# A change to a kernel

A Trainium2 kernel in Tile. Each change is traced through the code before it is run; then its result is given, and at the end why.

## The inputs

From the reference program:

~~~python
kernel_name = 'mk_gnn_resnorm_d1_gnn_r8_2c994b'
~~~

The reference program's inputs, by name, type and shape:

~~~text
x: float32 [6250, 64]
src: int32 [206250]
dst: int32 [206250]
edge_attr_64: float32 [206250, 64]
L0_gnn_u: float32 [1, 16]
L0_gnn_W1a: float32 [128, 128]
L0_gnn_b1a: float32 [128]
L0_gnn_W1b: float32 [64, 128]
L0_gnn_b1b: float32 [64]
L0_gnn_W2a: float32 [128, 128]
L0_gnn_b2a: float32 [128]
L0_gnn_W2b: float32 [64, 128]
L0_gnn_b2b: float32 [64]
L0_gnn_Wr: float32 [64, 128]
L0_gnn_br: float32 [64]
~~~

## The kernel

This version passes the check below. Parts that the changes do not touch are left out, as marked.

~~~python
import math
from contextlib import ExitStack
import concourse.bass as bass
import concourse.tile as tile
from concourse import mybir
from concourse._compat import with_exitstack
from concourse.masks import make_identity
F32 = mybir.dt.float32
F32R = mybir.dt.float32r
BF16 = mybir.dt.bfloat16
I32 = mybir.dt.int32
U16 = mybir.dt.uint16
# ... lines 13 to 15 left out
DRAM = bass.MemoryType.DRAM
P = 128
EPS = 1e-5
GRP = 52
SUB = 4
RUNS = 4
RED = 8
# ... lines 23 to 41 left out
):
    nc = tc.nc
    N, D = x.shape
    H = w1aT.shape[1]
    E = src.shape[0]
    NT = E // P
    NB = N // P + 1
    assert E % P == 0 and N % P != 0 and 2 * D == P and H == P
    NS = -(-(NT + NB) // (RUNS * RED)) * RUNS * RED
    RUN = NS // RUNS
    NPAD = NS - NT
    W = D + 2
    const = ctx.enter_context(tc.tile_pool(name="const", bufs=1))
    dram = ctx.enter_context(tc.tile_pool(name="dram", bufs=1, space=DRAM))
    rows = dram.tile([P * NS, W], F32, name="rows")
    sums = dram.tile([P * NS, D + 1], F32, name="sums")
# ... lines 58 to 71 left out
    before = const.tile([P, P], F32, name="before")
    nc.vector.tensor_scalar(before, diff_i, 0.0, None, op0=ALU.is_gt)
# ... lines 74 to 81 left out
    padrow = const.tile([P, W], F32, name="padrow")
    nc.vector.memset(padrow, 0.0)
    nc.vector.memset(padrow[:, D + 1 : D + 2], -1.0)
    eps = const.tile([P, 1], F32, name="eps")
    nc.vector.memset(eps, EPS)
    def load(ap, name):
        t = const.tile(list(ap.shape), F32, name=name)
        nc.scalar.dma_start(t, ap)
        return t
    def column(ap, name):
        t = const.tile([ap.shape[0], 1], F32, name=name)
        nc.scalar.dma_start(t, ap.rearrange("(p o) -> p o", o=1))
        return t
    def row(ap, name):
        t = const.tile([P, ap.shape[0]], F32, name=name)
        nc.scalar.dma_start(t, bass.AP(tensor=ap.tensor, offset=ap.offset, ap=[[0, P], [1, ap.shape[0]]]))
# ... lines 98 to 105 left out
    assert NT % GRP == 0 and GRP % SUB == 0
# ... lines 107 to 137 left out
    with tc.tile_pool(name="sort", bufs=1) as sp, tc.tile_pool(name="sort_ps", bufs=1, space=PSUM) as spp:
# ... lines 139 to 174 left out
        nc.vector.scalar_tensor_tensor(pads, tiles, float(P), total, op0=ALU.mult, op1=ALU.subtract)
# ... lines 176 to 190 left out
        for r in range(RUNS - 1):
            end = float((r + 1) * RUN - 1)
# ... lines 193 to 203 left out
    with (
        tc.tile_pool(name="slot", bufs=2) as slp,
        tc.tile_pool(name="slot1", bufs=1) as slp1,
        tc.tile_pool(name="orow", bufs=2) as op,
        tc.tile_pool(name="ew", bufs=3) as ew,
        tc.tile_pool(name="eps", bufs=2, space=PSUM) as eps_p,
    ):
# ... lines 211 to 213 left out
        def slots(c0, c1):
            n = c1 - c0
# ... lines 216 to 218 left out
            for b in range(NB):
                mask = slp.tile([P, n], U16, name="mask", padded_shape=[P, CH * GRP])
                nc.vector.tensor_scalar(mask, hi[:, c0:c1], float(b), None, op0=ALU.is_equal)
# ... lines 222 to 233 left out
            to_rows(rowidx[:, c0:c1], slot_i, n, slp1)
        def scatter(idx, data):
            s = nc.gpsimd.indirect_dma_start(
                out=rows,
# ... lines 238 to 243 left out
        def edges(g):
            msg = msgs.pop(g)
            orow = op.tile([P, GRP, W], F32, name="orow")
            nc.scalar.copy(orow[:, :, D:], aux[:, g * GRP : (g + 1) * GRP, :])
            for k0 in range(0, GRP, SUB):
# ... lines 249 to 260 left out
                nc.vector.tensor_add(
                    orow[:, k0 : k0 + SUB, :D], p2, b1b_t[:, None, :].to_broadcast([P, SUB, D])
# ... lines 263 to 280 left out
        for j in range(NPAD):
            scatter(padidx[:, j : j + 1], padrow)
# ... lines 283 to 285 left out
    np_ = ctx.enter_context(tc.tile_pool(name="node", bufs=1))
# ... lines 287 to 292 left out
    rows_v = rows.rearrange("(p r t) f -> p r t f", p=P, r=RUNS)
    sums_v = sums.rearrange("(p r t) f -> p r t f", p=P, r=RUNS)
    with (
        tc.tile_pool(name="rd", bufs=3) as rp,
        tc.tile_pool(name="rd_ps", bufs=6, space=PSUM) as rpp,
    ):
        was = None
        for t0 in range(0, RUN, RED):
            rt = rp.tile([P, RUNS, RED, W], F32, name="rt")
            nc.sync.dma_start(rt, rows_v[:, :, t0 : t0 + RED, :])
            oh = rp.tile([P, RUNS, RED, P], F32, name="oh")
            nc.vector.tensor_tensor(
                oh.rearrange("p r t n -> p (r t) n"),
                iota[:, None, :].to_broadcast([P, RUNS * RED, P]),
                rt.rearrange("p r t f -> p (r t) f")[:, :, D + 1 :].to_broadcast([P, RUNS * RED, P]),
# ... lines 308 to 310 left out
            for j in range(RED):
                ps = rpp.tile([P, RUNS, D + 1], F32, name="sum_ps")
                for r in range(RUNS):
                    nc.tensor.matmul(ps[:, r, :], oh[:, r, j, :], rt[:, r, j, : D + 1], start=True, stop=True)
                if was is None:
                    nc.vector.tensor_copy(acc[:, :, j, :], ps)
                else:
                    for r in range(RUNS):
                        t = r * RUN + t0 + j
# ... lines 320 to 326 left out
    with (
        tc.tile_pool(name="node1", bufs=1) as n1,
        tc.tile_pool(name="nw", bufs=3) as nw,
        tc.tile_pool(name="nw_ps", bufs=2, space=PSUM) as nps,
    ):
# ... lines 332 to 338 left out
        for r in range(RUNS - 1):
            part = n1.tile([P, NB, D + 1], F32, name="part")
            nc.vector.tensor_tensor(
                part,
                ends_at[:, r : r + 1, :].to_broadcast([P, NB, D + 1]),
                cross[:, r, :, None].to_broadcast([P, NB, D + 1]),
# ... lines 345 to 348 left out
        nc.vector.tensor_add(xb, zin[:, :, :D], br_t[:, None, :].to_broadcast([P, NB, D]))
# ... lines 350 to 352 left out
        for b0 in range(0, NB, SUB):
# ... lines 354 to 357 left out
            nc.vector.tensor_tensor(
                zin[:, bs, D:], agg[:, bs, :D], rc[:, bs, None].to_broadcast([P, n, D]), op=ALU.mult
# ... lines 360 to 379 left out
            st = nw.tile([P, SUB, 6], F32, name="st")
            for j in range(n):
                nc.vector.bn_stats(st[:, j, :], y[:, b0 + j, :])
                nc.vector.bn_aggr(mv[:, b0 + j, :], st[:, j, :])
# ... lines 384 to 386 left out
        for b in range(NB):
            nc.vector.tensor_scalar(
                y[:, b, :], y[:, b, :], mv[:, b, 0:1], rstd[:, b : b + 1], op0=ALU.subtract, op1=ALU.mult
            )
        nc.sync.dma_start(out[: NF * P].rearrange("(b p) f -> p b f", p=P), y[:, :NF, :])
        nc.sync.dma_start(out[NF * P :], y[:REM, NF, :])
NG = 13
WIN = 60
STEP = 43
EPOCHS = (114, 8, 2)
# ... lines 397 to 403 stand in the diff
SUMS, TILES = 3, 12
SEG = 9
PRE, AHEAD_FROM, EVERY = 9, 10, 2
RATES = {0: 55, 2: 18, 3: 10}
RING = 8
ROWS, EDGES, READS = 4, 4, 9
SPREAD = 4.8
EARLY = 30
# ... lines 412 to 420 stand in the diff
SORTED = 512
PACED = range(PRE, 123)
SIDES, ENATS, CHUNK = 2, 2, 2
ON_ACT = 1
NODES = 8
BANK = 512
def order_of(ngr):
    return [i * STEP % ngr for i in range(ngr)]
@with_exitstack
def fast_path(
# ... lines 431 to 453 left out
):
    nc = tc.nc
    D, N = xT.shape
    H = w1aT.shape[1]
    NT = srcT.shape[1]
    E = NT * P
    NB = N // P + 1
    NGR = NT // NG
    REM = N - (NB - 1) * P
    NE = len(EPOCHS)
    W = H + 2
    BLK = NG
    HALF = -(-NB // 2)
    COLS = BLK + 1
    T = COLS + 1
    FIXED = NB * SLOTS
    MAIN = WHOLE * SLOTS
    MID = FIXED - MAIN
    JT = JOINS * JOIN
    assert MAIN == RUN * (P - 2) and JOINS * MID == P - 2 and FIXED + SPARE <= SORTED and JOINS * SPARE == P
    WIDE = D + WIN
    order = order_of(NGR)
    assert NT % NG == 0 and NGR == sum(EPOCHS) and HEAD % BLK == 0 and sorted(order) == list(range(NGR))
    class Epoch:
        pass
    class Step:
        def __init__(self, epoch, at, lo, hi, last=False):
            self.epoch, self.at, self.lo, self.hi, self.last = epoch, at, lo, hi, last
    def joined(k):
        if not JOIN_FROM <= k < JOIN_TO:
            return 0
        return JOINS
# ... lines 486 to 491 left out
    def past_slots(nodes):
        mean = JOIN * P * nodes * (1 / N - 1 / E)
        at, first, second = math.exp(-mean), 0.0, 0.0
        for i in range(8 * SLOTS):
            more = max(0, i - SLOTS)
            first, second = first + more * at, second + more * more * at
            at *= mean / (i + 1)
        return first, second - first * first
    join_at = [sum(joined(j) for j in range(k)) for k in range(NGR + 1)]
    NJOIN = join_at[-1]
    def by_bin(of_bin, of_rest):
        return [of_bin] * (NB - 1) + [of_rest]
# ... lines 504 to 514 left out
    def own_of(b, nodes, k, lo, hi_):
        g = order[k]
        return max(
            0, min((g + hi_ / BLK) * N / NGR, b * P + nodes) - max((g + lo / BLK) * N / NGR, b * P)
        )
    epochs, at_blk = [], 0
    for e, n in enumerate(EPOCHS):
# ... lines 522 to 534 left out
        ep_.low = by_bin(low_of(0, n, ep_.first), low_of(NB - 1, n, ep_.first))
        ep_.steps, lo = [], by_bin(0, 0)
        for t in FULL[e]:
            at = next(k for k in range(n) if low_of(0, k, ep_.first) >= t)
            hi_ = by_bin(t, low_of(NB - 1, at, ep_.first))
            ep_.steps.append(Step(ep_, ep_.first + at, lo, hi_))
            lo = hi_
        assert all(a <= b for a, b in zip(lo, ep_.low))
        ep_.full = [*ep_.steps]
        if e == 0:
            mid = [(a + c) // 2 for a, c in zip(lo, ep_.cap)]
            ep_.steps.append(Step(ep_, ep_.end, lo, mid, True))
            lo = mid
        ep_.steps.append(Step(ep_, ep_.end, lo, ep_.cap, True))
        epochs.append(ep_)
    steps = [st for ep_ in epochs for st in ep_.steps]
# ... lines 551 to 562 stand in the diff
    const = ctx.enter_context(tc.tile_pool(name="fconst", bufs=1))
    dram = ctx.enter_context(tc.tile_pool(name="fdram", bufs=1, space=DRAM))
# ... lines 565 to 572 stand in the diff
    xrs = dram.tile([P, NB, D], F32, name="xrs")
    by_edge = ctx.enter_context(ExitStack())
    ep = by_edge.enter_context(tc.tile_pool(name="fedge", bufs=1))
    base_i = const.tile([1, NGR], I32, name="base_i")
    nc.sync.dma_start(base_i, first.rearrange("(o g) -> o g", o=1))
    rt_all = ep.tile([P, READS, RD * W], F32, name="rt")
    rts = [rt_all[:, i, :].rearrange("p (t f) -> p t f", f=W) for i in range(READS)]
    def lent(i, n):
        return rt_all.rearrange("p i f -> p (i f)")[:, i : i + n]
    src_i = lent(0, NT).bitcast(I32)
    nc.sync.dma_start(src_i[:, :HEAD], srcT[:, :HEAD])
    near_i = const.tile([P, NEAR], I32, name="near_i")
    nc.sync.dma_start(near_i[D:WIDE, :], first[:NEAR].rearrange("(o g) -> o g", o=1).to_broadcast([WIN, NEAR]))
    def load(ap, name):
        t = const.tile(list(ap.shape), F32, name=name)
        nc.sync.dma_start(t, ap)
        return t
    def column(ap, name):
        t = const.tile([ap.shape[0], 1], F32, name=name)
        nc.sync.dma_start(t, ap.rearrange("(p o) -> p o", o=1))
        return t
    w1x_t = const.tile([D + 1, H], F32, name="w1x_t")
# ... lines 595 to 597 left out
    mvs = const.tile([P, MV, W + 1], F32, name="mv")
    nc.vector.memset(mvs, 0.0)
    nc.scalar.dma_start(mvs[:D, :, :H], w1aT[D:, None, :].to_broadcast([D, MV, H]))
# ... lines 601 to 622 left out
    lo, hi = lohi[:, 0], lohi[:, 1]
    rowidx = ep.tile([P, RING * COLS], I32, name="rowidx")
    def bins(c0, c1):
        tmp_i = lent(NT, NT)[:, c0:c1].bitcast(I32)
        blks = slice(c0 // BLK, c1 // BLK)
        of = tmp_i.rearrange("p (k t) -> p k t", t=BLK)
        nc.vector.tensor_scalar(tmp_i, src_i[:, c0:c1], 7, None, op0=ALU.arith_shift_right)
        nc.vector.tensor_copy(hi[:, blks, :BLK], of)
        nc.vector.tensor_scalar(tmp_i, src_i[:, c0:c1], P - 1, None, op0=ALU.bitwise_and)
        nc.scalar.copy(lo[:, blks, :BLK], of)
    ident = const.tile([P, P], F32, name="ident")
    make_identity(nc, ident)
    nc.vector.tensor_copy(mvs[:, :, H:], ident[:, None, WIDE : WIDE + 3].to_broadcast([P, MV, 3]))
    nc.vector.tensor_tensor(mvs[:, :, W], mvs[:, :, W], mvs[:, :, H], op=ALU.add)
    padrow = const.tile([P, PADT * W], F32, name="padrow")
    nc.gpsimd.memset(padrow, 0.0)
    eps = const.tile([P, 1], F32, name="eps")
    nc.gpsimd.memset(eps, EPS)
    part = const.tile([P, NB, H + 1], F32, name="part")
    with (
        tc.tile_pool(name="orow", bufs=1) as op,
        tc.tile_pool(name="oh", bufs=3) as ohp,
        tc.tile_pool(name="slotp", bufs=1, space=PSUM) as slpp,
        tc.tile_pool(name="hps", bufs=1, space=PSUM) as hpp,
    ):
        class Places:
            def __init__(self, n):
                self.free = [hpp.tile([P, BANK], F32, name=f"h_ps{i}") for i in range(n)]
            def tile(self, shape, dtype, name, hold=False):
                place = self.free.pop(0)
                if not hold:
                    self.free.append(place)
                if len(shape) == 2:
                    return place[:, : shape[1]]
                return place[:, : shape[1] * shape[2]].rearrange("p (a b) -> p a b", b=shape[2])
            def kept(self, shape):
                return self.free[0], self.tile(shape, F32, "h_ps", hold=True)
        hp = Places(5)
        by_slot = ctx.enter_context(ExitStack())
        rp = by_slot.enter_context(tc.tile_pool(name="rhs", bufs=1))
        slp = by_slot.enter_context(tc.tile_pool(name="slot", bufs=2))
        slp1 = by_slot.enter_context(tc.tile_pool(name="slot1", bufs=1))
        slm = by_slot.enter_context(tc.tile_pool(name="joinp", bufs=4))
        orows = [op.tile([P, BLK, W], F32, name=f"orow{i}") for i in range(ROWS)]
        for r in orows:
            nc.gpsimd.memset(r[:, :, H], 1.0)
        sorts = [op.tile([P, JOINS * RUN + 1, W], F32, name=f"sorted{i}") for i in range(2)]
        overs = [op.tile([P, W + 1], F32, name=f"over{i}") for i in range(OVERS)]
# ... lines 671 to 673 left out
        class Top:
# ... lines 675 to 677 left out
            def tile(self, shape, dtype, name):
                return self.pool.tile(shape, dtype, name=name)
        def join_top():
# ... lines 681 to 685 left out
            t.rjs = [t.tile([P, JOINS * (FIXED + SPARE)], F32, f"rj{i}") for i in range(2)]
# ... lines 687 to 693 left out
        def last_top():
            top.held.close()
            t = Top("late")
            t.x = [t.tile([P, SUMS * P], F32, f"x_late{i}") for i in range(NODES)]
            t.xr = [t.tile([P, SUMS, D], F32, f"xr{i}") for i in range(NODES)]
# ... lines 699 to 714 left out
        def load_x(c):
            b0 = c * TILES
            n = min(TILES, NB - b0)
            have = min(N, (b0 + n) * P) - b0 * P
            x_of[c] = ohp.tile([P, TILES, P], F32, name="oh")
            x = x_of[c].rearrange("p b q -> p (b q)")
            if have < n * P:
                nc.vector.memset(x[:D, have : n * P], 0.0)
            nc.sync.dma_start(x_of[c][D : D + 1, :n, :], ones[:1, None, :].to_broadcast([1, n, P]))
            nc.sync.dma_start(x[:D, :have], xT[:, b0 * P : b0 * P + have])
        def load_nodes(i):
            if i < len(last_groups):
                b0, nb = bins_in(last_groups[i])
                nc.sync.dma_start(top.x[i % NODES][:, : nb * P], nqs[:, b0 * P : (b0 + nb) * P])
                nc.sync.dma_start(top.xr[i % NODES][:, :nb, :], xrs[:, b0 : b0 + nb, :])
        dst_j = lent(NT + HEAD, NGR * JT).bitcast(I32)
        base_j = lent(NT + HEAD + NGR * JT, NGR).bitcast(I32)
        assert HEAD + NGR * (JT + 1) <= NT
        def load_places():
            nc.sync.dma_start(dst_j, dstJ)
            nc.sync.dma_start(base_j, first.rearrange("(o g) -> o g", o=1).to_broadcast([P, NGR]))
        def joined_places():
            at_j = hp.tile([P, NGR], F32, name="h_ps")
            nc.vector.tensor_scalar(at_j, base_j, float(N - WIN), None, op0=ALU.min)
            nc.vector.tensor_tensor(
                rel_j, dst_j.rearrange("p (k t) -> p k t", t=JT), at_j[:, :, None].to_broadcast([P, NGR, JT]),
                op=ALU.subtract,
            )
# ... lines 743 to 750 left out
        def y_rows(c):
            b_hi = min(NB, (c + 1) * TILES)
            for b0 in range(c * TILES, b_hi, SUB):
                n = min(SUB, b_hi - b0)
                ps = hp.tile([P, SUB, H], F32, name="h_ps")
                for j in range(n):
                    b = b0 + j
                    nc.tensor.matmul(
                        ps[:, j, :], x_of[c][: D + 1, b - c * TILES, :], w1x_t, start=True, stop=True
                    )
                nc.scalar.copy(part[:, b0 : b0 + n, :H], ps[:, :n, :])
                if b0 + n == NB or (b0 + n) % (4 * SUB) == 0:
                    c0 = b0 // (4 * SUB) * (4 * SUB)
                    nc.scalar.dma_start(yv[:, c0 : b0 + n, :], part[:, c0 : b0 + n, :H])
        steady = slpp.tile([P, 512], F32, name="ramp")
        ramp = steady[:, : P // 2].bitcast(BF16)
# ... lines 767 to 796 left out
        state = {"rt": 0, "bad": 3}
# ... lines 798 to 802 left out
        assert RAMP + 2 + HALF * T + JT + NEAR + HALF <= BANK
        NQB = 2 * HALF
        assert NB == NQB - 1
# ... lines 806 to 813 left out
        NBAD = 15 + 5 * NE + 2 * sum(map(len, FULL))
        bad = const.tile([P, NBAD], F32, name="bad")
        nc.vector.memset(bad, 0.0)
        codes = [const.tile([P, SORTED], F32, name=f"codes{i}") for i in range(JOINS)]
        def join_consts():
            for i, c in enumerate(codes):
                mid, main, past_ = c[:, :MID], c[:, MID : FIXED], c[:, FIXED : FIXED + SPARE]
                if i > 0:
                    past_, main, mid = c[:, :SPARE], c[:, SPARE : SPARE + MAIN], c[:, SPARE + MAIN : FIXED + SPARE]
                nc.vector.memset(c[:, FIXED + SPARE :], -1.0)
                main = main.rearrange("p (r a b) -> p a r b", a=PARTS, r=RUN)
                mid = mid.rearrange("p (a b r) -> p a r b", a=PARTS, r=RUN)
                for a in range(PARTS):
                    for of, b0, n in ((main, 0, WHOLE), (mid, WHOLE, NB - WHOLE)):
                        for r in range(RUN):
                            nc.vector.tensor_scalar(
                                of[:, a, r], ramp[:, b0 : b0 + n], 64.0, BIG + a * RUN + r, op0=ALU.mult, op1=ALU.add
                            )
                nc.vector.tensor_scalar(past_, ramp[:, :SPARE], 2.0, 2 * BIG, op0=ALU.mult, op1=ALU.add)
        def wrong(tot, tiles, sign, pool):
            for b0, b1 in ((0, NB - 1), (NB - 1, NB)):
                assert len(set(tiles[b0:b1])) == 1
# ... lines 836 to 842 left out
        for ep_ in epochs:
            ep_.room = const.tile([P, NB], F32, name=f"room{ep_.name}{ep_.first}")
            runs = [b for b in range(NB) if b == 0 or ep_.cap[b] != ep_.cap[b - 1]]
            for b0, b1 in zip(runs, [*runs[1:], NB]):
# ... lines 847 to 854 left out
        def tiles_of(lo, hi_):
            t0 = lo
            while t0 < hi_:
                n = -(-(hi_ - t0) // -(-(hi_ - t0) // RD))
# ... lines 859 to 861 left out
        def bins_of(k):
            ep_ = epoch_of[k]
            j0, n = JOIN * joined(k), counted(k)
            oh = ohs.pop(k)
# ... lines 866 to 869 left out
            by_bin = oh.rearrange("p (b t) -> p b t", t=t)
            if j0:
                g = joined(k)
                joh = johs[k] = slp.tile([P, JOIN, g, NQB], BF16, name="joh", padded_shape=[P, JOIN, JOINS, NQB])
                nc.vector.tensor_tensor(
                    joh,
                    ramp[:, None, None, :NQB].to_broadcast([P, JOIN, g, NQB]),
                    hi[:, k, :j0].rearrange("p (j t) -> p t j", t=JOIN)[:, :, :, None].to_broadcast([P, JOIN, g, NQB]),
                    op=ALU.is_equal,
                )
            nc.vector.tensor_tensor(
                by_bin[:, :, 1:],
                bin_ramp[:, :, None].to_broadcast([P, 2 * HALF, n]),
                hi[:, k : k + 1, j0 : j0 + n].to_broadcast([P, 2 * HALF, n]),
                op=ALU.is_equal,
            )
            nc.vector.tensor_tensor_scan(had, on[:, : 2 * HALF * t], oh, 0.0, op0=ALU.mult, op1=ALU.add)
            oh, had = (v.rearrange("p (b t) -> p b t", t=t) for v in (oh, had))
            hads[k] = had
            return oh, had
        johs = {}
        ohs = {}
        def carried(k):
            t = counted(k) + 1
            oh = ohs[k] = slp.tile([P, 2 * HALF * t], BF16, name="bins", padded_shape=[P, 2 * HALF * T])
            by_bin = oh.rearrange("p (b t) -> p b t", t=t)
            if k == epoch_of[k].first:
                nc.vector.memset(by_bin[:, :, 0], 0.0)
            elif k < JOIN_FROM:
                nc.vector.tensor_tensor(
                    by_bin[:, :, 0], hads[k - 1][:, :, BLK], ramp[:, 1:2].to_broadcast([P, 2 * HALF]), op=ALU.mult
                )
            else:
                nc.scalar.copy(by_bin[:, :, 0], hads[k - 1][:, :, counted(k - 1)])
# ... lines 904 to 910 left out
        def counts_of(k, oh, had):
            for i, v in enumerate(places(k)):
                b = slice(i * v.shape[1], (i + 1) * v.shape[1])
                nc.tensor.matmul(v, less_ones, had[:, b, :], start=True, stop=False)
                nc.tensor.matmul(v[:, :, : counted(k)], less_before, oh[:, b, 1:], start=False, stop=True)
        def join_ranks(k):
            g = joined(k)
            v, oh = ranks(k), johs[k]
            nc.tensor.matmul(v, before_w, oh, start=True, stop=False)
            for t in range(1, JOIN):
                nc.tensor.matmul(v[:, t:], one_w, oh[:, : JOIN - t], start=False, stop=t == JOIN - 1)
# ... lines 922 to 924 left out
        def join_places(k):
# ... lines 926 to 928 left out
            at = slm.tile([P, JT], F32, name="z_at")[:, :n]
            nc.vector.tensor_reduce(at.rearrange("p (j t) -> p j t", t=JOIN), v, axis=mybir.AxisListType.X, op=ALU.max)
            more = slm.tile([P, JOIN, JOINS], BF16, name="z_more")
            nc.vector.tensor_scalar(
                more.rearrange("p t j -> p j t"), at.rearrange("p (j t) -> p j t", t=JOIN), BIG + SLOTS - 0.5, 2.0,
                op0=ALU.is_gt, op1=ALU.mult,
            )
            nc.vector.scalar_tensor_tensor(at, hi[:, k, :n], 64.0, at, op0=ALU.mult, op1=ALU.add)
            placed[k] = at, more
# ... lines 938 to 943 left out
        def join_at_slots(k):
            g = joined(k)
            n = JOIN * g
            at, _ = placed.pop(k)
            z = z_acts[k] = slm.tile([P, JT], F32, name="z_act")[:, :n]
            nc.vector.tensor_tensor(
                z.rearrange("p (j t) -> p j t", t=JOIN), past(k).rearrange("p t j -> p j t"),
                at.rearrange("p (j t) -> p j t", t=JOIN), op=ALU.max,
# ... lines 952 to 955 left out
        def slots(k):
            ep_ = epoch_of[k]
            at = (k - ep_.first) % SEG
            first_at = ep_.trash + ep_.stride - 1 - BIG
            if at == 0:
# ... lines 961 to 965 left out
            if over(k):
                nc.vector.tensor_scalar(
                    state["bin"][:, at, BLK:], hi[:, k, BLK:], float(ep_.stride), first_at, op0=ALU.mult, op1=ALU.add
# ... lines 969 to 983 left out
            nc.vector.scalar_tensor_tensor(
                rowidx[:, k % RING * COLS + j0 :][:, :n], row[:, 0], BIG - max(ep_.stride, ep_.trash) + 1,
                state["bin"][:, at, j0 : j0 + n], op0=ALU.max, op1=ALU.add,
            )
            if k + 1 == EARLY:
# ... lines 989 to 991 left out
            for st in ep_.full:
                if k + 1 == st.at:
                    full = slp1.tile([P, 2 * HALF], F32, name="full")
                    by_now(full)
                    wrong(full, st.hi, ALU.is_lt, slp)
# ... lines 997 to 1005 left out
        def marks(k, i):
            m = top.marks[(join_at[k] + i) % MARKS]
            z = z_ps[:, i * JOIN : (i + 1) * JOIN]
            n = JOIN - ON_ACT
            nc.vector.tensor_tensor(
                m[:, :n, :], codes[i][:, None, :].to_broadcast([P, n, SORTED]),
                z[:, :n, None].to_broadcast([P, n, SORTED]), op=ALU.is_equal,
# ... lines 1013 to 1016 left out
        def side(k, part_of):
# ... lines 1018 to 1022 left out
            elif part_of == 1:
                nc.vector.tensor_tensor(
                    s[:, :n, D:WIDE], ramp[:, None, :WIN].to_broadcast([P, n, WIN]),
                    rel_j[:, k, :n, None].to_broadcast([P, n, WIN]), op=ALU.is_equal,
# ... lines 1027 to 1029 left out
        def join(k, i):
            s, m = top.sides[k % SIDES], top.marks[(join_at[k] + i) % MARKS]
            ps = hp.tile([P, SORTED], F32, name="h_ps")
            for t in range(JOIN):
                at = i * JOIN + t
                of = (s[:, at, :], top.rests[k % SIDES][:, at, :])
                last = t == JOIN - 1
                for p, w in enumerate(of[::-1] if last else of):
                    done[k, f"turn{i}"] = nc.tensor.matmul(
                        ps[: w.shape[1], :], w, m[:, t, :], start=t + p == 0, stop=last and p == 1
                    ).ins.name
            rj = top.rjs[k % 2]
            if i == 0:
                nc.scalar.copy(rj[:, MID:][:, : FIXED + SPARE], ps[:, : FIXED + SPARE])
            else:
                nc.scalar.copy(rj[:, MID + FIXED + SPARE :], ps[:, : SPARE + MAIN])
                nc.scalar.copy(rj[:, :MID], ps[:, SPARE + MAIN : FIXED + SPARE])
        def join_rows(k):
            _, _, m = made[k]
            rj, rows, q = top.rjs[k % 2], sorts[k % 2], P - 2
            mains = (JOINS * MID, JOINS * MID + MAIN + JOINS * SPARE)
            for i, c0 in enumerate(mains):
                ps = hp.tile([P, BANK], F32, name="h_ps")
                for j in range(RUN):
                    done[k, "join"] = nc.tensor.matmul(
                        ps[:q, j * W : (j + 1) * W], rj[:, c0 + j * q : c0 + (j + 1) * q], m[:, :W], start=True, stop=True
                    ).ins.name
                nc.scalar.activation(
                    rows[:q, i * RUN : (i + 1) * RUN, :], ps[:q, : RUN * W].rearrange("p (j f) -> p j f", f=W), AF.Relu
                )
            ps = hp.tile([P, BANK], F32, name="h_ps")
            nc.tensor.matmul(ps[:q, :W], rj[:, :q], m[:, :W], start=True, stop=True)
            nc.tensor.matmul(ps[:, W : 2 * W + 1], rj[:, mains[0] + MAIN :][:, :P], m, start=True, stop=True)
            nc.scalar.activation(overs[k % OVERS], ps[:, W : 2 * W + 1], AF.Relu)
            nc.scalar.activation(rows[:q, JOINS * RUN, :], ps[:q, :W], AF.Relu)
        def join_store(k):
            q, j, rows = P - 2, join_at[k], sorts[k % 2]
            nc.sync.dma_start(
                fixed.rows[0][j * MAIN : (j + JOINS) * MAIN].rearrange("(i q r) f -> q i (r f)", q=q, r=RUN),
                rows[:q, : JOINS * RUN, :].rearrange("p (i r) f -> p i (r f)", r=RUN),
            )
            nc.sync.dma_start(fixed.rows[1][j * MID : (j + JOINS) * MID], rows[:q, JOINS * RUN, :])
            nc.vector.tensor_scalar(hi[:, k + OVER, BLK:], overs[k % OVERS][:, W:], -1.0, None, op0=ALU.add)
        def group(g):
            n = direct(g)
            rhs = rhss[g % EDGES][:, : n * P]
            if g < NEAR:
                all_of = dst[((g + 1) * NG - n) * P : (g + 1) * NG * P].rearrange("(o e) -> o e", o=1)
                s = nc.sync.dma_start(rhs[D:WIDE, :].bitcast(I32), all_of.to_broadcast([WIN, n * P]))
# ... lines 1079 to 1086 left out
            s = nc.sync.dma_start(
                rel,
                relt[g : g + 1, (NG - n) * P :].rearrange("o (h e) -> o h e", h=2).to_broadcast([WIN, 2, half]),
# ... lines 1090 to 1093 left out
            nc.sync.dma_start(m[D:WIDE, :H], ytab[bass.ds(w, WIN), :])
            return rhs, rel, m
        def columns(g, part_of=0):
# ... lines 1097 to 1106 left out
            if part_of == 0:
                nc.vector.tensor_tensor(
                    rhs[D:WIDE, :], rhs[D:WIDE, :].bitcast(I32),
                    near_f[D:WIDE, g : g + 1].to_broadcast([WIN, direct(g) * P]), op=ALU.is_equal,
                )
        def window(g):
            ps = hp.tile([P, H], F32, name="h_ps")
            nc.tensor.matmul(ps[D:WIDE, :], near[: D + 1, g, :], w1x_t, start=True, stop=True)
            nc.scalar.copy(mv[g % MV][D:WIDE, :H], ps[D:WIDE, :])
# ... lines 1116 to 1119 left out
        def reached(k, share):
            names = [name for at, name in phases[k] if at <= share * phases[k][-1][0]]
            return names[-1] if names else phases[k - 1][-1][1]
        def low_bits(k):
            j0 = JOIN * joined(k)
            nc.scalar.copy(orow_of(k, j0, BLK - j0)[:, :, H + 1], lo[:, k, j0:BLK])
        def hidden(k, parts):
            rhs, _, m = made[k]
            for k0, n in parts:
                ps = hp.tile([P, SUB, H], F32, name="h_ps")
                for j in range(n):
                    c = k0 + j
                    of = c - (BLK - direct(k))
                    done[k, c] = nc.tensor.matmul(
                        ps[:, j, :], rhs[:WIDE, of * P : (of + 1) * P], m[:WIDE, :H], start=True, stop=True
                    ).ins.name
                phase(k, 4 * H * n, done[k, c])
                nc.scalar.activation(orow_of(k, k0, n)[:, :, :H], ps[:, :n, :], AF.Relu)
        def scatter(k):
# ... lines 1139 to 1141 left out
            def behind_clears(s, is_first):
                if k == EARLY and is_first:
# ... lines 1144 to 1150 left out
            def ones_(j):
                t = k * COLS + j
                s = nc.gpsimd.indirect_dma_start(
                    out=ep_.rows,
# ... lines 1155 to 1157 left out
                    in_=overs[(k - OVER) % OVERS][:, :W] if j == BLK else orow_of(k, j)[:, 0, :],
# ... lines 1159 to 1170 left out
                if later:
                    tc.add_manual_dep(
                        s.ins, later,
                        mybir.DependencyInfo(mybir.DependencyClass.Sync, mybir.DependencyReason.DATA),
                        reason="first-layer rows are kept ahead of the scatters",
                    )
                for i, st in enumerate(ep_.full):
                    if st.at <= k:
                        tc.declare_no_dep(s.ins, group=f"reads{i}", reason="later edges have later slots")
                if k < EARLY:
                    tc.declare_no_dep(s.ins, group="cleared", reason="no edge has these slots yet")
                behind_clears(s, j == j0)
            for j in range(j0, j0 + counted(k)):
                ones_(j)
# ... lines 1185 to 1196 stand in the diff
            step = (NB - 1) // CLEAR
            parts = [(i * step, (i + 1) * step)] + [(NB - 1, NB)] * (i == CLEAR - 1)
            for b0, b1 in parts:
                lo, hi_ = ep_.low[b0], max(ep_.top[b0:b1])
                lo, hi_ = ep_.stride // P - hi_, ep_.stride // P - lo
                for l in range(lo, hi_, PADT):
                    c = min(l + PADT, hi_)
                    s = nc.scalar.dma_start(
                        v[b0:b1, l * P : c * P, :].rearrange("b (p r) f -> p b (r f)", p=P),
                        padrow[:, None, : (c - l) * W].to_broadcast([P, b1 - b0, (c - l) * W]),
                    )
                    if e == 0:
                        tc.declare_no_dep(s.ins, group="slots0", reason="no edge has these slots yet")
                        tc.add_to_no_dep_group("cleared", s.ins)
                        cleared.append(s.ins)
        def read(k, st, b0, nb, t0, n):
            rt = rts[state["rt"] % READS][:, : nb * n, :]
# ... lines 1214 to 1222 stand in the diff
                        p0 : p0 + P, (b0 - c0) * RUN * W : (b0 - c0 + nb) * RUN * W
                    ],
                )
                return rt
            v = rows_of(ep_)[b0 : b0 + nb, ep_.stride - (t0 + n) * P : ep_.stride - t0 * P, :]
            s = nc.sync.dma_start(
                rt.rearrange("p (b t) f -> p b (t f)", b=nb), v.rearrange("b (p t) f -> p b (t f)", p=P)
            )
            if not st.last:
                for j in range(st.at, k + 1):
                    tc.declare_no_dep(s.ins, group=f"{ep_.name}block{j}", reason="later edges have later slots")
                tc.add_to_no_dep_group(f"{ep_.name}reads{ep_.full.index(st)}", s.ins)
            of = range(max(st.at - 1 - LEAD, ep_.first) * COLS, st.at * COLS)
            for t in of:
                if t not in scattered:
                    continue
                tc.add_manual_dep(
                    s.ins, scattered[t],
                    mybir.DependencyInfo(mybir.DependencyClass.Sync, mybir.DependencyReason.DATA),
                    reason="edges that may have these slots",
                )
            return rt
# ... lines 1245 to 1255 stand in the diff
            return res
        def summed(reads, oh, of_bin, bins):
            tiles, at_tile = {b: [] for b in bins}, 0
            for st, b0, nb, t0, n, rt in reads:
                for j in range(nb):
                    if b0 + j in tiles:
                        tiles[b0 + j] += [(at_tile + t, rt[:, j * n + t, : H + 1]) for t in range(n)]
                    at_tile += n
            work = 0
# ... lines 1265 to 1271 stand in the diff
        def groups_of(stage):
            def size(b):
                return sum(st.hi[b] - st.lo[b] for st in stage)
            runs = []
            for b in range(NB):
                if size(b) == 0:
                    continue
                if not runs or len(runs[-1]) == SUMS or sum(map(size, runs[-1])) + size(b) > TILES:
                    runs.append([])
                runs[-1].append(b)
            res = []
            for run in runs:
                reads = []
                for st in stage:
                    i = 0
                    while i < len(run):
                        lo, hi_ = st.lo[run[i]], st.hi[run[i]]
                        nb, c = 1, hi_ - lo
                        while (
                            i + nb < len(run) and (st.lo[run[i + nb]], st.hi[run[i + nb]]) == (lo, hi_)
                            and (nb + 1) * c <= RD and not (st.epoch is fixed and run[i] + nb == WHOLE)
                        ):
                            nb += 1
                        reads += [(st, run[i], nb, t0, n) for t0, n in tiles_of(lo, hi_)]
                        i += nb
                res.append(reads)
            return res
# ... lines 1299 to 1301 left out
        last_groups = groups_of((steps[-1],))
# ... lines 1303 to 1307 left out
        def mark():
            if issued:
                g = issued.pop(0)
                g.oh = nodes_of(g.reads)
                marked.append(g)
        def collect(n):
            while len(totals) > n:
# ... lines 1315 to 1317 left out
                assert len({b in begun for b in bins_}) == 1
# ... lines 1319 to 1324 left out
        def sum_first(k):
# ... lines 1326 to 1329 left out
            g.place, g.ps = hp.kept([P, SUMS, H + 1])
            g.half = range(g.b0, g.b0 + -(-g.nb // 2))
            work, done[k, "first"] = summed(g.reads, g.oh, lambda b: g.ps[:, b - g.b0, :], g.half)
# ... lines 1333 to 1335 left out
        def sum_rest(k, g):
            if g.nb > len(g.half):
                work, done[k, "rest"] = summed(
                    g.reads, g.oh, lambda b: g.ps[:, b - g.b0, :], range(g.half.stop, g.b0 + g.nb)
# ... lines 1340 to 1344 left out
            mark()
            collect(1)
            return g
        def sum_next(k):
            return sum_rest(k, sum_first(k))
        epoch_of = [ep_ for ep_ in epochs for _ in range(ep_.end - ep_.first)]
        def tiles_in(groups):
            return sum(nb * n for g in groups for _, _, nb, _, n in g)
        groups_at, queue, credit = [[] for _ in range(NGR + 1)], [], 0
        early_on = epochs[0].full
# ... lines 1355 to 1361 stand in the diff
        for k in range(NGR + 1):
            for stage, at in zip(summing, open_at):
                if k == at:
                    queue += groups_of(stage)
            if k == NGR:
                groups_at[k] = queue
                break
            until = min(o for o in opens if o > k)
            credit += min(RATES[joined(k)], max(tiles_in(queue) - credit, 0) / (until - k))
            while queue and credit > 0:
# ... lines 1372 to 1379 left out
        for e in range(1, NE):
            clears.update({EARLY - 23 + 24 * e + 2 * i: (e, i) for i in range(CLEAR)})
        assert max(clears) < EPOCHS[0] and 5 + 2 * CLEAR <= EARLY
        def centred(w):
            n = w.shape[0]
# ... lines 1385 to 1415 left out
        assert JOIN_FROM - 3 < AHEAD_FROM - 1 and max(nodes_at) < JOIN_TO
# ... lines 1417 to 1426 left out
        assert NEXT % (SEG * BLK) == 0 and NEXT // BLK > max(bins_at) + 3
# ... lines 1428 to 1434 left out
        for k, ep_ in enumerate(epoch_of):
# ... lines 1436 to 1465 left out
            if k > 0 and joined(k - 1):
                join_rows(k - 1)
                made.pop(k - 1)
            if joined(k):
                g = sum_first(k) if due > 0 else None
            for i in range(1, joined(k)):
                marks(k, i)
            if after:
                side(k + 1, 0)
            if k + 2 < NEAR:
                window(k + 2)
            if k == JOIN_TO + 2:
                top = last_top()
# ... lines 1479 to 1495 stand in the diff
            if k == NEAR - 5:
                nc.sync.dma_start(src_i[:, HEAD:], srcT[:, HEAD:])
            if k in bins_at:
                bins(*bins_at[k])
            if k in range_at:
                i, o = range_at[k]
                nc.vector.tensor_reduce(out_of[:NGR, i : i + 1], rel, axis=mybir.AxisListType.X, op=o)
            if k == 1:
                wn1b, wn2b = load(w1b, "wn1b"), load(w2b, "wn2b")
                b1b_c, b2b_c = column(b1b, "b1b_c"), column(b2b, "b2b_c")
                w2x_t = const.tile([D + 1, H], F32, name="w2x_t")
# ... lines 1507 to 1513 left out
            if k == 4:
# ... lines 1515 to 1523 left out
                wps = hp.tile([P, H + D], F32, name="h_ps")
                nc.tensor.matmul(wps[D : D + 1, :H], b1b_c, w2m_t, start=True, stop=True)
                nc.tensor.matmul(wps[D : D + 1, H:], b2b_c, wrz_t, start=True, stop=True)
                nc.vector.tensor_add(w2x_t[D:, :], w2x_t[D:, :], wps[D : D + 1, :H])
                nc.vector.tensor_add(wrx_t[D:, :], wrx_t[D:, :], wps[D : D + 1, H:])
# ... lines 1529 to 1531 left out
                wps = hp.tile([P, D + 1], F32, name="h_ps")
                nc.tensor.transpose(wps, w2x_t, ident[: D + 1, : D + 1])
                w2x_r = top.nx[:, : D + 1]
                nc.vector.tensor_copy(w2x_r, wps)
                wps = hp.tile([P, D], F32, name="h_ps")
                nc.tensor.matmul(wps[: D + 1, :], w2x_r, wzz_t, start=True, stop=True)
                nc.vector.tensor_add(wrx_t, wrx_t, wps[: D + 1, :])
                nc.vector.tensor_scalar(w2x_t, w2x_t, -1.0, None, op0=ALU.mult)
            if k in nodes_at:
                nodes_ahead(nodes_at[k])
            if k - 1 in nodes_at:
# ... lines 1543 to 1550 stand in the diff
            if not joined(k):
                g = sum_first(k) if due > 0 else None
            if k + 1 < NGR:
                slots(k + 1)
            if after:
                join_places(k + 1)
                side(k + 1, 2)
            if k > 0:
                hidden(k, (last_part,))
            for i in range(joined(k)):
                join(k, i)
# ... lines 1562 to 1577 left out
            if k > 0 and joined(k - 1):
                join_store(k - 1)
            if k >= LEAD:
                scatter(k - LEAD)
            for i in range(1, due):
                sum_next(k)
                issue(k)
            if due == 0:
                collect(0)
            if k == 1:
                y_rows(0)
# ... lines 1589 to 1595 stand in the diff
                places_in_windows()
        for k in range(NGR - LEAD, NGR):
            scatter(k)
        to_issue += groups_at[NGR]
        issue(NGR)
        while issued or marked:
            sum_next(NGR)
            issue(NGR)
        NF = N // P
        with tc.tile_pool(name="nw2", bufs=2) as nw2, tc.tile_pool(name="nw", bufs=3) as nw, tc.tile_pool(
            name="nw1", bufs=1
        ) as nw1, tc.tile_pool(name="nw5", bufs=5) as nw5:
            class Nodes:
                def __init__(self, g, i):
                    self.b0, self.nb = g.b0, g.nb
                    self.bins = slice(g.b0, g.b0 + g.nb)
                    self.nq, self.xr, self.i = top.x[i % NODES][:, : g.nb * P], top.xr[i % NODES], i
                def means(self):
                    rc = nw.tile([P, SUMS], F32, name="rc")[:, : self.nb]
                    nc.vector.tensor_scalar(rc, part[:, self.bins, H], 1.0, None, op0=ALU.max)
                    nc.vector.reciprocal(rc, rc)
                    self.rc = rc
                def scaled(self):
                    self.agg = nw2.tile([P, SUMS, H], F32, name="agg")
                    nc.gpsimd.tensor_tensor(
                        self.agg[:, : self.nb, :], part[:, self.bins, :H],
                        self.rc[:, :, None].to_broadcast([P, self.nb, H]), op=ALU.mult,
# ... lines 1623 to 1633 left out
                def residual(self):
# ... lines 1635 to 1639 left out
                    load_nodes(self.i + NODES)
# ... lines 1641 to 1653 left out
                def written(self):
# ... lines 1655 to 1660 left out
                    by.tensor_tensor(
                        y[:, :n, :], y[:, :n, :], rstd[:, :n, None].to_broadcast([P, n, D]), op=ALU.mult
# ... lines 1663 to 1698 left out
            nc.vector.tensor_scalar(
                cnt_all, part[:, :, H], 0.0, None, op0=ALU.add, op1=ALU.add, accum_out=sum_all
# ... lines 1701 to 1710 left out
            assert state["bad"] <= NBAD
# ... lines 1712 to 1720 left out
def kernel(**inputs):
# ... lines 1722 to 1725 left out
    n, e = x.shape[0], src.shape[0]
# ... lines 1727 to 1730 left out
    of = (np.asarray(order_of(src.size // (P * NG)))[:, None] * (P * NG) + np.arange(P * NG)).reshape(-1)
    src_o, dst_o, edge_o = src[of], dst[of], edge[of]
    firsts = [a.reshape((-1, NG, P) + a.shape[1:])[:, : JOINS * JOIN] for a in (edge_o, dst_o)]
    arrays = {
# ... lines 1735 to 1743 left out
        "edgeJ": firsts[0].transpose(0, 2, 1, 3).reshape(-1, P, JOINS * JOIN * edge.shape[1]),
# ... lines 1745 to 1752 left out
    ap = {
        k: nc.dram_tensor(k, a.shape, mybir.dt.from_np(a.dtype), kind="ExternalInput").ap()
# ... lines 1755 to 1757 left out
    out = nc.dram_tensor("out_dram", x.shape, F32, kind="ExternalOutput").ap()
    weights = [ap[k] for k in _WEIGHTS]
    with tile.TileContext(nc) as tc:
        with tc.tile_pool(name="flag", bufs=1) as fp:
# ... lines 1762 to 1769 left out
~~~

## The check

Each version is built for the chip and then run in the instruction-level simulator with its race detector on. The run must end, and the outputs must be finite and agree with the reference within bounds. A version can fail by a data race, a semaphore race, a deadlock, NaN or inf, wrong values, a read of memory that it has not written, or a refusal by the build. The simulator fills memory that was never written with NaN and refuses most reads of bytes that still belong to an earlier tile. Tile gives a tile its slot at its first write; tiles of one tag take their slots in the order in which the code first writes them, while other ready work may be reordered; a deadlock over slots is found when the kernel is built.

## Change 1, to the kernel above

~~~diff
--- before.py
+++ after.py
@@ -397,7 +397,7 @@
 NEAR = 8
 HEAD = 117
 NEXT = 468
-FULL = ((3, 6, 9, 12), (1,), ())
+FULL = ((3, 6, 9, 12, 15), (1,), ())
 BIG = 2.0**20
 LATE = 3
 RD = 6
@@ -412,9 +412,10 @@
 CLEAR = 12
 LEAD = 2
 JOIN, JOINS, MARKS = 3, 2, 3
-JOIN_FROM, JOIN_TO = 4, 110
+JOIN_FROM, JOIN_TO = 2, 115
 SLOTS, PARTS, WHOLE = 9, 3, 42
 RUN = SLOTS // PARTS
+GROUPS = 5
 SPARE = 64
 OVER = 4
 OVERS = 7
@@ -551,12 +552,15 @@
     fixed = Epoch()
     fixed.name, fixed.first, fixed.end = "fixed", JOIN_FROM, JOIN_TO
     fixed.steps, lo = [], by_bin(0, 0)
-    GROUPS = -(-NJOIN * PARTS // P)
     for i in range(GROUPS):
-        at = next(k for k in range(JOIN_TO + 1) if join_at[k] * PARTS >= min(P * (i + 1), NJOIN * PARTS))
+        at = next(k for k in range(JOIN_TO + 1) if join_at[k] * PARTS >= P * (i + 1))
         hi_ = by_bin((i + 1) * RUN, (i + 1) * RUN)
         fixed.steps.append(Step(fixed, at, lo, hi_))
         lo = hi_
+    FEW = NJOIN * PARTS - GROUPS * P
+    assert 0 < FEW * RUN <= P
+    hi_ = by_bin(GROUPS * RUN + 1, GROUPS * RUN + 1)
+    few = Step(fixed, JOIN_TO, lo, hi_)
     for ep_ in epochs:
         ep_.name, ep_.stride, ep_.top = "", max(ep_.cap) * P, ep_.cap
     PADT = 4
@@ -565,8 +569,7 @@
     for e, ep_ in enumerate(epochs):
         ep_.trash = P * sum(over(k) for k in range(ep_.first, ep_.end))
         ep_.rows = dram.tile([ep_.trash + NB * ep_.stride, W], F32, name=f"rows{e}")
-    ALL = -(-GROUPS * P // (PARTS * JOINS)) * JOINS
-    fixed.rows = [dram.tile([ALL * n, W], F32, name=f"fixed{n}") for n in (MAIN, MID)]
+    fixed.rows = [dram.tile([NJOIN * n, W], F32, name=f"fixed{n}") for n in (MAIN, MID)]
     relt = dram.tile([NGR, NG * P], BF16, name="relt")
     ytab = dram.tile([NB * P, H], F32, name="ytab")
     nqs = dram.tile([P, NB * P], F32, name="nqs")
@@ -1185,12 +1188,6 @@
         cleared, scattered = [], {}
         def rows_of(ep_):
             return ep_.rows[ep_.trash :].rearrange("(b s) f -> b s f", b=NB)
-        def clear_rest():
-            q = P - 2
-            for rows, n in zip(fixed.rows, (MAIN, MID)):
-                if ALL > NJOIN:
-                    v = rows[NJOIN * n :].rearrange("(q r) f -> q r f", q=q)
-                    nc.scalar.dma_start(v, padrow[:q, None, :W].to_broadcast([q, v.shape[1], W]))
         def clear(e, i):
             ep_ = epochs[e]
             v = rows_of(ep_)
@@ -1214,9 +1211,14 @@
             state["rt"] += 1
             ep_ = st.epoch
             if ep_ is fixed:
-                assert n == RUN
                 p0, i = t0 // RUN * P, int(b0 >= WHOLE)
                 c0, n_b = ((0, WHOLE), (WHOLE, NB - WHOLE))[i]
+                if n < RUN:
+                    q = FEW * RUN
+                    of = fixed.rows[i].rearrange("(p b r) f -> b p r f", b=n_b, r=RUN)
+                    for b in range(nb):
+                        nc.sync.dma_start(rt[:q, b, :], of[b0 - c0 + b, GROUPS * P :])
+                    return rt[:q]
                 nc.sync.dma_start(
                     rt.rearrange("p t f -> p (t f)"),
                     fixed.rows[i].rearrange("(p s) f -> p (s f)", s=n_b * RUN)[
@@ -1245,11 +1247,11 @@
         def nodes_of(reads):
             res, at_tile = ohp.tile([P, TILES, P], F32, name="oh"), 0
             for _, _, nb, _, n, rt in reads:
-                node = rt[:, :, H + 1]
+                node, q = rt[:, :, H + 1], rt.shape[0]
                 nc.vector.tensor_tensor(
-                    res[:, at_tile : at_tile + nb * n, :],
-                    ramp[:, None, :].to_broadcast([P, nb * n, P]),
-                    node[:, :, None].to_broadcast([P, nb * n, P]),
+                    res[:q, at_tile : at_tile + nb * n, :],
+                    ramp[:q, None, :].to_broadcast([q, nb * n, P]),
+                    node[:, :, None].to_broadcast([q, nb * n, P]),
                     op=ALU.is_equal,
                 )
                 at_tile += nb * n
@@ -1265,7 +1267,7 @@
             for b, of in tiles.items():
                 for i, (at, rows) in enumerate(of):
                     m = nc.tensor.matmul(
-                        of_bin(b), oh[:, at, :], rows, start=i == 0, stop=i == len(of) - 1
+                        of_bin(b), oh[: rows.shape[0], at, :], rows, start=i == 0, stop=i == len(of) - 1
                     )
                     work += 4 * (H + 1)
             return work, m.ins.name
@@ -1355,7 +1357,8 @@
         assert len(early_on) <= len(fixed.steps)
         summing = [
             *zip(early_on, fixed.steps),
-            *((st,) for st in (*fixed.steps[len(early_on) :], *steps[len(early_on) : -1])),
+            (steps[len(early_on)], few),
+            *((st,) for st in (*fixed.steps[len(early_on) :], *steps[len(early_on) + 1 : -1])),
         ]
         open_at = [min(max(st.at for st in stage) + LATE, NGR) for stage in summing]
         opens = sorted({*open_at, NGR})
@@ -1479,17 +1482,16 @@
             if 0 <= k - JOIN_TO - 3 < NODES:
                 load_nodes(k - JOIN_TO - 3)
             if k == 0:
+                load_places()
                 for c in range(3):
                     load_x(c)
             if k == 1:
-                load_places()
                 load_dst()
-            if k == 2:
-                for c in range(3, -(-NB // TILES)):
-                    load_x(c)
             if k + 2 < NGR:
                 columns(k + 2)
                 ahead = bins_of(k + 2)
+            if k == JOIN_FROM - 1:
+                joined_places()
             if after:
                 join_ranks(k + 1)
                 side(k + 1, 1)
@@ -1543,8 +1545,6 @@
                 nodes_store(nodes_at[k - 1])
             if k + 1 in nodes_at:
                 nodes_load(nodes_at[k + 1])
-            if k == EARLY:
-                clear_rest()
             if k in clears:
                 clear(*clears[k])
             issue(k)
@@ -1589,7 +1589,8 @@
             if k == 2:
                 y_rows(1)
                 y_rows(2)
-                joined_places()
+                for c in range(3, -(-NB // TILES)):
+                    load_x(c)
             if k == 3:
                 for c in range(3, -(-NB // TILES)):
                     y_rows(c)
~~~

### Trace

1. Diff, in order.
- `FULL` for epoch 0 gains 15.
- `JOIN_FROM, JOIN_TO` go from 4, 110 to 2, 115, and `GROUPS = 5` becomes a constant.
- A partial step `few` is added.
- `fixed.rows` (DRAM) now has `NJOIN * n` rows, and `clear_rest` and its call go.
- `read` gains a branch for `n < RUN` that returns `rt[:q]`. `nodes_of` and `summed` follow `q` partitions in tag "oh" and in the matmul.
- `summing` pairs `steps[5]` with `few`.
- `load_places` moves to k=0, `joined_places` to k=1, and the later `load_x` calls to after `y_rows(2)`.

2. Constants. `NGR = 114+8+2 = 124`. `MAIN = 42*9 = 378 = 3*126`. `2*MID = 126` gives `MID = 63`, so `FIXED = 441` and `NB = 49`. `NJOIN = 113*2 = 226`, and `NJOIN*PARTS = 678`. `FEW = 678-640 = 38`, and `FEW*RUN = 114 <= 128`, so the assert holds. The last fixed step needs `join_at*3 >= 640`, so join_at = 214 and k = 109; the `next` finds it.

3. Does the partial read name the right rows? `few` has lo=15 and hi=16, so `tiles_of` gives n=1, and `n < RUN` takes the new branch. For i=0, `fixed.rows[0]` has 226*378 rows, and `(p b r)` with b=42, r=3 gives p=678. For i=1, 226*63/(7*3) = 678. `[640:]` leaves [38, 3, W], which is 114 rows, against the destination [114, W]. The passing `clear` already pairs a [4,128,x] side with a [128,4,x] side, so differing shapes of equal count are accepted. The SBUF side walks partitions only in dim 0, as the Trainium skill's DMA page requires. `join_store` writes main rows in order (join, a, b, r), and `codes` orders mid as (a b r), so the pattern picks one bin. The rows match.

4. Is anything past partition 114 read? `nodes_of` writes `res[:q]`, and `summed` takes `oh[: rows.shape[0], at, :]` with rows from `rt[:q]`. Both matmul operands have 114 partitions starting at 0, and the output has 128. An ordinary full read keeps q=128. No stale partition enters.

5. Who wrote those DRAM rows? The last join is k=114, and `join_store(114)` runs at k=115. `few.at = 115`, and the stage opens at 115+3 = 118, later in the code. No no-dep group is declared for these accesses, so Tile orders the read after the write. The full groups read p below 640 and `few` reads 640 to 677, so nothing beyond `NJOIN` remains for `clear_rest` to cover.

6. `summing`: `early_on` has 5 steps and `fixed.steps` has 5, so the assert holds. `steps` for epoch 0 are five full, mid and last, so `steps[5]` is mid, and `steps[6:-1]` holds the rest. Each stage appears once. The existence of a k for t=15 rests on `low_of`, which is left out. Roughly, 810 direct tiles over 49 bins is 16.5, plus about 1 of overflow, less about 1.8 of spread: 15.7. That is plausible.

7. "oh" slots, 3 bufs: `load_x(0..2)` at k=0; `y_rows(0)` at k=1; `y_rows(1)`, `y_rows(2)` at k=2, and then `load_x(3)`, `load_x(4)`. Every slot reused has its reader earlier in the code. `y_rows(3)` follows at k=3. No cycle.

8. Places: `dst_j` is loaded at k=0, and `joined_places` at k=1 stands before `side(k + 1, 1)`, which reads `rel_j` for k=2. The bins temporary of the first call covers lent(NT, HEAD) and `dst_j` starts at NT+HEAD; later bins wait for `src_i[:, HEAD:]` at k=3. Disjoint or ordered. Whether `top` and the side loads for k=2 are prepared in time lies in left-out lines; the assert names `JOIN_FROM - 3`, now -1, but the deciding lines are not printed.

9. Overflow: `hi[:, k + OVER, BLK:]` reaches group 118, in epoch 1. `ep_.trash` is summed per epoch through `over`, so epoch 1 gets trash space, and `first_at` uses it. The printed formulas are per epoch.

10. The tail uses `JOIN_TO` too. `if k == JOIN_TO + 2: top = last_top()` moves from k=112 to k=117. `if 0 <= k - JOIN_TO - 3 < NODES: load_nodes(k - JOIN_TO - 3)` ran before at k=113 to 120, indices 0 to 7. Now k=118 gives 0, k=120 gives 2, and k=123 gives 5. The loop is `enumerate(epoch_of)`, whose length is 124, so k ends at 123. Do indices 6 and 7 get loaded elsewhere? The code after the loop scatters, issues and sums, with no `load_nodes`. The later call printed is `load_nodes(self.i + NODES)`, which starts at index 8. So `x_late6`, `x_late7`, `xr6` and `xr7` get no data for groups 6 and 7 in any printed line.

11. Are those groups real? `last_groups` covers 49 bins, at most `SUMS = 3` per group, so there are at least 17. `Nodes(g, 6)` takes `top.x[6]` and `top.xr[6]`, fresh tiles of the new "late" pool. The writes for index 14 come only from `residual` of node 6. Its own query and residual rows are therefore read before any write. A left-out line in the node tail could still load them, but none is printed.

12. Weighing. The partial read, its matmuls and the moved loads close. The shortened preload is deterministic: six of eight node buffers are filled. The forecast is a read of never-written bytes of `x_late6` or `xr6`, which the simulator fills with NaN. A build refusal from the early-join setup at k=-1 is a lesser possibility in unseen lines.

Verdict before the run: it reads memory that it has not written, or goes out of bounds (chance of passing: 22 in 100).

### Result

The version read memory that it had not written, or went out of bounds.

~~~text
RuntimeError: Attempt to read data for sbuf tensor x_late6_15984 (id: 1036) accessed memory that's potentially conflicting with
  - marks1_172 (line 682, id: 44)
~~~

## Trying a fix

Step 10 found this fault. The refused read of `x_late6_15984` is node buffer 6, which no load has written; its bytes still belong to `marks1_172`. The repair has to load the indices that the shortened loop leaves over, and keep `JOIN_TO` at 115.

~~~diff
--- before.py
+++ after.py
@@ -1596,4 +1596,6 @@
                     y_rows(c)
                 places_in_windows()
+        for i in range(NGR - JOIN_TO - 3, NODES):
+            load_nodes(i)
         for k in range(NGR - LEAD, NGR):
             scatter(k)
~~~

The added range is 6 to 7, so all eight node buffers are loaded once before the node tail, and index 8 onward still comes from `load_nodes(self.i + NODES)`. With `JOIN_TO` at 110 the range would be empty. No tile or space is added. The risk is a second fault that the refused read hid, likely in the tail or in wrong sums from the partial step; the trace closed most of those paths. Chance of passing: 82 in 100.

The patched version passed the check.

The pass confirms that buffers 6 and 7 were the only fault the check could see; the patched version was not run on a chip. The patch cures it: the missing data is loaded before the node loop reads it. All of the change stays. What it gives up is issuing these two loads inside the loop. The line `if 0 <= k - JOIN_TO - 3 < NODES:` could be mended instead, to issue more than one index per group.

## Why change 1 failed

The rule that decides the case stands under "The check": the simulator refuses most reads of bytes that still belong to an earlier tile, and this read is one of those. `last_top` closes `top.held` before it makes the late tiles, so they can lie on bytes of the earlier pool. Before the change the eight preloads fell at k = 113 to 120, inside the loop. By the code, a chip would use leftover bytes as node inputs and give wrong rows.

The trace in hindsight. Steps 10 and 11 decided it and hold.

Step 12 forecast "never-written bytes of `x_late6` or `xr6`, which the simulator fills with NaN". The bytes belonged to an earlier tile, and the read was refused.

Step 3 is false where it says that `clear` pairs a [4,128,x] side with a [128,4,x] side. The pattern `"b (p r) f -> p b (r f)"` puts the partitions first, so both sides there have the shape [128, 4, x], and the line is no precedent for copying [38, 3, W] rows into [114, W]. That the tools accept such a copy is shown by the passing run, not by `clear`.

Step 6 estimated 15.7 tiles with `low_of` left out. Step 8 took the range of the first `bins` call from left-out lines and left the setup of `top` for k=2 open. The patched version keeps all of that, so the build accepts it and the simulator raises no fault. The partial read, the moved loads and the removal of `clear_rest` passed in the same run, though none was tested alone.

To carry over. When a constant that offsets a one-per-trip preload inside a finite loop is moved, recount the last index issued before the loop ends against the number of buffers that the tail reads.
